# A change to a kernel

A Trainium2 kernel in Tile for eight cores. Each change is traced through the code before it is run; then its result is given, and at the end why.

## The inputs

From the reference program:

~~~python
kernel_name = 'mk_xattn_ffn_d1_seqx_r4_2a7713'
~~~

The reference program's inputs, by name, type and shape, before any split over the cores:

~~~text
x: bfloat16 [2, 1024, 256]
ctx_1024: bfloat16 [2, 64, 256]
L0_xattn_W1: bfloat16 [256, 256]
L0_xattn_b1: bfloat16 [256]
L0_xattn_W2: bfloat16 [256, 256]
L0_xattn_b2: bfloat16 [256]
L0_xattn_gamma: bfloat16 [256]
L0_xattn_beta: bfloat16 [256]
L0_ffn_Wr: bfloat16 [8, 256]
L0_ffn_W1: bfloat16 [8, 1024, 256]
L0_ffn_W2: bfloat16 [8, 256, 512]
~~~

## The kernel

This version passes the check below.

~~~python
from contextlib import ExitStack
from concourse import mybir
from concourse.libnrt import PhysicalAddress, logical_to_physical_core_id
from concourse.kernels.custom_comms.operand import get_peer_info
BF = mybir.dt.bfloat16
F32 = mybir.dt.float32
U32 = mybir.dt.uint32
ACT = mybir.ActivationFunctionType
ALU = mybir.AluOpType
ET = mybir.EngineType
GROUP = [list(range(8))]
NCH = 4
CAP = 128
LIMIT = CAP
def input_shard_spec():
    return {
        "x": (None, ("core_a", "core_b", "hbm"), None),
        "L0_ffn_W1": (("core_a", "core_b", "hbm"), None, None),
        "L0_ffn_W2": (("core_a", "core_b", "hbm"), None, None),
    }
def kernel(tc, ins, outs):
    nc = tc.nc
    V, S, G, T = nc.vector, nc.scalar, nc.gpsimd, nc.tensor
    out = outs[0]
    TT = range(2)
    with ExitStack() as es:
        pool = es.enter_context(tc.sbuf_pool(name="sb", bufs=1))
        wk = es.enter_context(tc.sbuf_pool(name="wk", bufs=2))
        hk = es.enter_context(tc.sbuf_pool(name="hk", bufs=4))
        pp = es.enter_context(tc.psum_pool(name="pp", bufs=8))
        es.enter_context(tc.manual_schedule(engines={ET.PE, ET.DVE, ET.Activation, ET.Pool, ET.SP}))
        def ps(shape, dt=F32):
            return pp.tile(shape, dt, name="ps")
        w1n = pool.tile([128, 8, 256], BF, name="w1n")
        w2n = pool.tile([128, 2, 512], BF, name="w2n")
        x_sb = pool.tile([128, 2, 256], BF, name="x_sb")
        ctx_sb = pool.tile([128, 256], BF, name="ctx_sb")
        w1x = pool.tile([128, 2, 256], BF, name="w1x")
        w2x = pool.tile([128, 2, 256], BF, name="w2x")
        rows = [pool.tile([1, 256], BF, name=f"row{i}") for i in range(4)]
        gb = [pool.tile([128, 256], BF, name=f"gb{i}") for i in range(2)]
        wr_sb = pool.tile([8, 256], BF, name="wr_sb")
        ld = nc.sync.dma_start
        ld(out=x_sb[:], in_=ins["x"].rearrange("t p c -> p t c"))
        nc.scalar.dma_start(out=ctx_sb[:], in_=ins["ctx_1024"].rearrange("b u c -> (b u) c"))
        ld(out=w1n[:], in_=ins["L0_ffn_W1"][0].rearrange("(t p) c -> p t c", p=128))
        ld(out=w2n[:], in_=ins["L0_ffn_W2"][0].rearrange("(t p) f -> p t f", p=128))
        for i, k in enumerate(("gamma", "beta", "b1")):
            ld(out=rows[i][:], in_=ins["L0_xattn_" + k][None, :])
        ld(out=w1x[:], in_=ins["L0_xattn_W1"].rearrange("(t p) c -> p t c", p=128))
        ld(out=rows[3][:], in_=ins["L0_xattn_b2"][None, :])
        ld(out=w2x[:], in_=ins["L0_xattn_W2"].rearrange("(t p) c -> p t c", p=128))
        ones_b = pool.tile([128, 128], BF, name="ones_b")
        V.memset(ones_b[:], 1.0)
        cst = pool.tile([128, 3], F32, name="cst")
        for i, v in enumerate((1.0, -0.5, 0.5)):
            V.memset(cst[:, i:i + 1], v)
        ones_f = pool.tile([128, 128], F32, name="ones_f")
        V.memset(ones_f[:], 1.0)
        warm = pool.tile([128, 1], F32, name="warm")
        S.activation(out=warm[:], in_=cst[:, 0:1], func=ACT.Exp)
        ident = pool.tile([128, 128], BF, name="ident")
        G.affine_select(out=ident[:], in_=ones_b[:], pattern=[[-1, 128]], compare_op=ALU.is_equal, fill=0.0, base=0, channel_multiplier=1)
        tri = pool.tile([128, 128], BF, name="tri")
        G.affine_select(out=tri[:], in_=ones_b[:], pattern=[[1, 128]], compare_op=ALU.is_gt, fill=0.0, base=0, channel_multiplier=-1)
        cum = [pool.tile([128, 128], BF, name=f"cum{t}") for t in TT]
        V.scalar_tensor_tensor(out=cum[0][:], in0=ident[:], scalar=-128.0, in1=tri[:], op0=ALU.mult, op1=ALU.add)
        V.scalar_tensor_tensor(out=cum[1][:], in0=ident[:], scalar=128.0, in1=tri[:], op0=ALU.mult, op1=ALU.subtract)
        G.dma_start(out=wr_sb[:], in_=ins["L0_ffn_Wr"][:, :])
        for i, k in enumerate(("gamma", "beta")):
            G.dma_start(out=gb[i][:], in_=ins["L0_xattn_" + k][None, :].broadcast_to([128, 256]))
        ident_f = pool.tile([128, 128], F32, name="ident_f")
        G.affine_select(out=ident_f[:], in_=ones_f[:], pattern=[[-1, 128]], compare_op=ALU.is_equal, fill=0.0, base=0, channel_multiplier=1)
        iota8 = pool.tile([128, 8], F32, name="iota8")
        G.iota(iota8[:], pattern=[[1, 8]], base=0, channel_multiplier=0, allow_small_or_imprecise_dtypes=True)
        iot = [pool.tile([128, 128], BF, name=f"iot{t}") for t in TT]
        G.iota(iot[0][:], pattern=[[1, 128]], base=-128, channel_multiplier=0, allow_small_or_imprecise_dtypes=True)
        G.iota(iot[1][:], pattern=[[1, 128]], base=1, channel_multiplier=0, allow_small_or_imprecise_dtypes=True)
        D = [dict() for _ in TT]
        def wt(t, key, shape, dt=F32):
            D[t][key] = wk.tile(shape, dt, name=key)
            return D[t][key]
        def bn(t, src, key):
            st = wt(t, key + "st", [128, 6])
            V.bn_stats(out=st[:], in_=src)
        def agg(t, key):
            mv = wt(t, key + "mv", [128, 2])
            V.bn_aggr(out=mv[:], in_=D[t][key + "st"][:])
        def rstd(t, eps, key, dt=F32, power=1):
            ve = wt(t, key + "ve", [128, 1])
            V.tensor_scalar(out=ve[:], in0=D[t][key + "mv"][:, 1:2], scalar1=eps, scalar2=None, op0=ALU.add)
            rs = wt(t, key + "rs", [128, 1], dt)
            G.tensor_tensor(out=rs[:], in0=ve[:], in1=cst[:, power:power + 1], op=ALU.pow)
        def aggr(t, eps, key, *k):
            agg(t, key)
            rstd(t, eps, key, *k)
        mine = [pool.tile([128, 768], BF, name=f"mine{j}") for j in range(NCH)]
        every = [pool.tile([128, 8, 768], BF, name=f"every{j}") for j in range(NCH)]
        own = {}
        cc_es = ExitStack()
        cc1 = cc_es.enter_context(tc.collective(replica_groups=GROUP, shared_outs=[e[:] for e in every], sems=NCH))
        def own_t(j, part):
            if part == 0:
                own[j] = ps([128, 768], BF)
                for ct in range(2):
                    for vg in range(2):
                        o = (ct * 2 + vg) * 128
                        T.transpose(own[j][:, o:o + 128], w1n[:, vg * 4 + j, ct * 128:(ct + 1) * 128], ident[:])
            else:
                for ct in range(2):
                    T.transpose(own[j][:, 512 + ct * 128:512 + (ct + 1) * 128], w2n[:, ct, j * 128:(j + 1) * 128], ident[:])
        def own_send(j):
            cc1.remote_dma_broadcast_einops(every[j][:], mine[j][:], remote_sem=cc1.sems[j], repeat="R p f -> S p R f")
        dm = ps([128, 128])
        def spin(n):
            for _ in range(n):
                T.matmul(dm[:], lhsT=ones_b[:], rhs=ones_b[:], start=True, stop=True)
        x1 = [pool.tile([128, 256], F32, name=f"x1_{t}") for t in TT]
        xb = [pool.tile([128, 256], F32, name=f"xb{t}") for t in TT]
        gbc = pool.tile([128, 2, 2], F32, name="gbc")
        bcol = pool.tile([128, 2], BF, name="bcol")
        b1r = pool.tile([128, 256], BF, name="b1r")
        b2r = pool.tile([128, 256], BF, name="b2r")
        srs = [pool.tile([128, 128], BF, name=f"sr{t}") for t in TT]
        pes = [pool.tile([128, 128], BF, name=f"pe{t}") for t in TT]
        for r in (*pes, b1r, b2r, *srs):
            V.memset(r[:], 0.0)
        gw = pool.tile([128, 2, 8], F32, name="gw")
        wh = pool.tile([128, 2, 2, 8], BF, name="wh")
        xg = [pool.tile([128, 2, 2, CAP], BF, name=f"xg{pr}") for pr in range(4)]
        def attn_y(t):
            d = D[t]
            y = wt(t, "y", [128, 256], BF)
            V.scalar_tensor_tensor(out=y[:], in0=d["va"][:], scalar=d["ri"][:], in1=d["q"][:], op0=ALU.mult, op1=ALU.add)
            p = d["yTp"] = ps([128, 2, 128], BF)
            for ct in range(2):
                T.transpose(p[:, ct, :], y[:, ct * 128:(ct + 1) * 128], ident[:])
            d["yT"] = [wk.tile([128, 128], BF, name=f"yT{ct}") for ct in range(2)]
        def yt(t):
            for ct in range(2):
                S.activation(out=D[t]["yT"][ct][:], in_=D[t]["yTp"][:, ct, :], func=ACT.Copy, scale=gbc[:, 0, ct:ct + 1])
        def attn_h(t):
            d = D[t]
            p = d["hp"] = ps([128, 2, 128])
            for dt in range(2):
                for ct in range(2):
                    T.matmul(p[:, dt, :], lhsT=w1x[:, ct, dt * 128:(dt + 1) * 128], rhs=d["yT"][ct][:], start=(ct == 0 and dt == 0), stop=False, skip_group_check=True)
        def std_row(t):
            d = D[t]
            p = ps([1, 128], BF)
            T.transpose(p[:], d["brs"][:], ident[:])
            d["sr"] = srs[t]
            V.tensor_copy(srs[t][0:1, :], p[:])
        def relu(t):
            d = D[t]
            for dt in range(2):
                T.matmul(d["hp"][:, dt, :], lhsT=b1r[:, dt * 128:(dt + 1) * 128], rhs=d["sr"][:], start=False, stop=True, skip_group_check=True)
            hid = wt(t, "hid", [128, 2, 128], BF)
            S.activation(out=hid[:], in_=d["hp"][:], func=ACT.Relu)
        def z_a(t):
            d = D[t]
            z = d["z"] = ps([128, 256])
            T.matmul(z[:], lhsT=d["sr"][:], rhs=b2r[:], start=True, stop=False)
            for ct in range(2):
                T.matmul(z[:, ct * 128:(ct + 1) * 128], lhsT=d["yT"][ct][:], rhs=ident[:], start=False, stop=False, skip_group_check=True)
        def z_b(t):
            d = D[t]
            for dt in range(2):
                T.matmul(d["z"][:], lhsT=d["hid"][:, dt, :], rhs=w2x[:, dt, :], start=False, stop=(dt == 1))
        def zt_a(t):
            d = D[t]
            zt = d["zT"] = ps([128, 2, 128])
            for ct in range(2):
                T.matmul(zt[:, ct, :], lhsT=b2r[:, ct * 128:(ct + 1) * 128], rhs=d["sr"][:], start=(ct == 0), stop=False, skip_group_check=True)
                T.matmul(zt[:, ct, :], lhsT=ident[:], rhs=d["yT"][ct][:], start=False, stop=False, skip_group_check=True)
        def zt_b(t):
            d = D[t]
            for ct in range(2):
                for dt in range(2):
                    T.matmul(d["zT"][:, ct, :], lhsT=w2x[:, dt, ct * 128:(ct + 1) * 128], rhs=d["hid"][:, dt, :], start=False, stop=(dt == 1), skip_group_check=True)
            zs = wt(t, "zs", [128, 2, 128])
            S.copy(zs[:], d["zT"][:])
        def ve2(t):
            v = wt(t, "ve2", [128, 1])
            V.tensor_scalar(out=v[:], in0=D[t]["bve"][:], scalar1=1e-6, scalar2=None, op0=ALU.mult)
        def stats_z(t):
            d = D[t]
            bn(t, d["z"][:], "c")
            aggr(t, d["ve2"][:], "c")
        def xlogit(t):
            d = D[t]
            p = ps([128, 8])
            n = 0
            for src in (d["xT"], bcol):
                for i in range(2):
                    for ct in range(2):
                        l = src[:, ct, :] if src is not bcol else bcol[:, ct:ct + 1].broadcast_to([128, 128])
                        T.matmul(p[:], lhsT=l, rhs=wh[:, i, ct, :], start=(n == 0), stop=(n == 7))
                        n += 1
            xl = wt(t, "xl", [128, 8])
            S.copy(xl[:], p[:])
        def zlogit(t):
            d = D[t]
            p = d["lgp"] = ps([128, 8])
            for ct in range(2):
                T.matmul(p[:], lhsT=d["zs"][:, ct, :], rhs=gw[:, ct, :], start=(ct == 0), stop=(ct == 1))
        def x1_a(t):
            a = wt(t, "a", [128, 256])
            V.scalar_tensor_tensor(out=a[:], in0=D[t]["z"][:], scalar=D[t]["cmv"][:, 0:1], in1=gb[0][:], op0=ALU.subtract, op1=ALU.mult)
        def x1_b(t):
            d = D[t]
            V.scalar_tensor_tensor(out=x1[t][:], in0=d["a"][:], scalar=d["crs"][:], in1=xb[t][:], op0=ALU.mult, op1=ALU.add)
        def stats_x1(t):
            d = D[t]
            bn(t, x1[t][:], "d")
            aggr(t, 1e-5, "d")
        def norm(t):
            d = D[t]
            nm = wt(t, "nm", [128, 1])
            V.tensor_scalar(out=nm[:], in0=d["dmv"][:, 0:1], scalar1=d["drs"][:], scalar2=-1.0, op0=ALU.mult, op1=ALU.mult)
            xn = wt(t, "xn", [128, 256], BF)
            S.activation(out=xn[:], in_=x1[t][:], func=ACT.Identity, scale=d["drs"][:], bias=nm[:])
        def route(t):
            d = D[t]
            lg = wt(t, "lg", [128, 8])
            V.scalar_tensor_tensor(out=lg[:], in0=d["lgp"][:], scalar=d["crs"][:], in1=d["xl"][:], op0=ALU.mult, op1=ALU.add)
            yield
            m8 = wt(t, "m8", [128, 8])
            V.max(out=m8[:], in_=lg[:])
            yield
            mk = wt(t, "mk", [128, 9], BF)
            V.tensor_scalar(out=mk[:, 0:8], in0=lg[:], scalar1=m8[:, 1:2], scalar2=None, op0=ALU.is_ge)
            p = ps([128, 8])
            T.matmul(p[:], lhsT=cum[t][:], rhs=mk[:, 0:8], start=True, stop=True)
            yield
            pb = wt(t, "pb", [128, 8])
            V.tensor_copy(pb[:], p[:])
            d["sh"] = [wk.tile([128, 2, CAP], BF, name=f"sh{pr}") for pr in range(4)]
            yield
        def onehot(t, e, eng=V):
            eng.tensor_scalar(out=D[t]["sh"][e // 2][:, e % 2, :], in0=iot[t][:], scalar1=D[t]["pb"][:, e:e + 1], scalar2=None, op0=ALU.is_equal)
        def gather(pr):
            p = ps([128, 2, 2, CAP])
            e = pr * 2
            for ct in range(2):
                for t in TT:
                    T.matmul(p[:, ct, :, :], lhsT=D[t]["xn"][:, ct * 128:(ct + 1) * 128], rhs=D[t]["sh"][pr][:], start=(t == 0 and ct == 0), stop=(t == 1), skip_group_check=True)
            S.copy(xg[pr][:], p[:])
        xp = []
        spin(18)
        for t in TT:
            p = ps([128, 2, 128], BF)
            xp.append(p)
            for ct in range(2):
                T.transpose(p[:, ct, :], x_sb[:, t, ct * 128:(ct + 1) * 128], ident[:])
            wt(t, "xT", [128, 2, 128], BF)
        spin(6)
        ks = pool.tile([128, 1], F32, name="ks")
        kj = pool.tile([128, 256], BF, name="kj")
        S.activation(out=kj[:], in_=ctx_sb[:], func=ACT.Copy, scale=1.0 / 256, accum_out=ks[:])
        S.copy(D[0]["xT"][:], xp[0][:])
        S.copy(D[1]["xT"][:], xp[1][:])
        bn(0, x_sb[:, 0, :], "a")
        bn(1, x_sb[:, 1, :], "a")
        aggr(0, 1e-5, "a")
        kc = pool.tile([128, 256], BF, name="kc")
        V.tensor_scalar(out=kc[:], in0=ctx_sb[:], scalar1=ks[:], scalar2=None, op0=ALU.subtract)
        kp = ps([128, 2, 128], BF)
        for ct in range(2):
            T.transpose(kp[:, ct, :], kc[:, ct * 128:(ct + 1) * 128], ident[:])
        spin(4)
        aggr(1, 1e-5, "a")
        kct = [pool.tile([128, 2, 64], BF, name=f"kct{t}") for t in TT]
        for t in TT:
            V.tensor_scalar(out=kct[t][:], in0=kp[:, :, t * 64:(t + 1) * 64], scalar1=1.0 / 16, scalar2=None, op0=ALU.mult)
        ws = [pool.tile([8, 1], F32, name=f"ws{i}") for i in range(2)]
        wj = pool.tile([8, 256], BF, name="wj")
        wc = [pool.tile([8, 256], F32, name=f"wc{i}") for i in range(2)]
        wg = pool.tile([8, 256], F32, name="wg")
        S.activation(out=wj[:], in_=wr_sb[:], func=ACT.Copy, scale=1.0 / 256, accum_out=ws[0][:])
        G.tensor_scalar(out=wc[0][:], in0=wr_sb[:], scalar1=ws[0][:], scalar2=None, op0=ALU.subtract)
        G.tensor_tensor(out=wg[:], in0=wc[0][:], in1=gb[0][0:8, :], op=ALU.mult)
        for t in TT:
            p = D[t]["sc"] = ps([128, 64])
            for ct in range(2):
                T.matmul(p[:], lhsT=D[t]["xT"][:, ct, :], rhs=kct[t][:, ct, :], start=(ct == 0), stop=(ct == 1))
        own_t(0, 0)
        spin(8)
        own_t(0, 1)
        for t in TT:
            mx = wt(t, "mx", [128, 1])
            V.reduce_max(mx[:], D[t]["sc"][:], axis=mybir.AxisListType.X)
        for t in TT:
            d = D[t]
            nb = wt(t, "nb", [128, 1])
            V.tensor_scalar(out=nb[:], in0=d["mx"][:], scalar1=d["ars"][:], scalar2=-1.0, op0=ALU.mult, op1=ALU.mult)
            pe = pes[t]
            sm = wt(t, "sm", [128, 1])
            S.activation(out=pe[:, t * 64:(t + 1) * 64], in_=d["sc"][:], func=ACT.Exp, bias=nb[:], scale=d["ars"][:], accum_out=sm[:])
            wt(t, "pT", [128, 128], BF)
            d["pTp"] = ps([128, 128], BF)
            T.transpose(d["pTp"][:], pe[:], ident[:])
            d["va"] = ps([128, 256])
        def qn(t):
            q = wt(t, "q", [128, 256])
            V.tensor_scalar(out=q[:], in0=x_sb[:, t, :], scalar1=D[t]["amv"][:, 0:1], scalar2=D[t]["ars"][:], op0=ALU.subtract, op1=ALU.mult)
        qn(0)
        qn(1)
        for t in TT:
            ri = wt(t, "ri", [128, 1])
            V.reciprocal(ri[:], D[t]["sm"][:])
            V.tensor_copy(D[t]["pT"][:], D[t]["pTp"][:])
        S.copy(mine[0][:], own[0][:])
        for t in TT:
            T.matmul(D[t]["va"][:], lhsT=D[t]["pT"][:], rhs=kc[:], start=True, stop=True)
        gp = ps([128, 2, 2])
        for i in range(2):
            for ct in range(2):
                T.matmul(gp[:, i, ct:ct + 1], lhsT=rows[i][:, ct * 128:(ct + 1) * 128], rhs=ones_b[0:1, 0:1], start=True, stop=True)
        G.tensor_tensor(out=xb[0][:], in0=x_sb[:, 0, :], in1=gb[1][:], op=ALU.add)
        own_send(0)
        S.activation(out=wj[:], in_=wg[:], func=ACT.Copy, scale=1.0 / 256, accum_out=ws[1][:])
        attn_y(0)
        V.tensor_copy(gbc[:], gp[:])
        V.tensor_copy(bcol[:], gp[:, 1, :])
        own_t(1, 0)
        attn_y(1)
        bn(0, D[0]["y"][:], "b")
        bn(1, D[1]["y"][:], "b")
        agg(0, "b")
        agg(1, "b")
        G.tensor_tensor(out=b2r[0:1, :], in0=rows[1][:], in1=rows[3][:], op=ALU.add)
        G.tensor_scalar(out=wc[1][:], in0=wg[:], scalar1=ws[1][:], scalar2=None, op0=ALU.subtract)
        rstd(0, 1e-6, "b", BF, 2)
        rstd(1, 1e-6, "b", BF, 2)
        yt(0)
        yt(1)
        own_t(1, 1)
        S.copy(mine[1][:], own[1][:])
        p = ps([1, 256])
        T.matmul(p[:], lhsT=ones_b[0:1, 0:1], rhs=rows[2][:], start=True, stop=False)
        for ct in range(2):
            T.matmul(p[:], lhsT=bcol[:, ct:ct + 1], rhs=w1x[:, ct, :], start=False, stop=(ct == 1))
        attn_h(0)
        S.copy(b1r[0:1, :], p[:])
        attn_h(1)
        spin(2)
        std_row(0)
        p = ps([128, 2, 2, 8])
        for i in range(2):
            for ct in range(2):
                T.transpose(p[:, i, ct, :], wc[i][:, ct * 128:(ct + 1) * 128], ident_f[0:8, 0:8])
        std_row(1)
        G.tensor_tensor(out=xb[1][:], in0=x_sb[:, 1, :], in1=gb[1][:], op=ALU.add)
        own_send(1)
        relu(0)
        z_a(0)
        relu(1)
        V.tensor_copy(gw[:], p[:, 1, :, :])
        V.tensor_copy(wh[:, 0, :, :], p[:, 0, :, :])
        V.tensor_tensor(out=wh[:, 1, :, :], in0=p[:, 0, :, :], in1=wh[:, 0, :, :], op=ALU.subtract)
        z_a(1)
        z_b(0)
        zt_a(0)
        z_b(1)
        ve2(0)
        ve2(1)
        stats_z(0)
        x1_a(0)
        stats_z(1)
        zt_b(0)
        zt_a(1)
        zt_b(1)
        xlogit(0)
        xlogit(1)
        own_t(2, 0)
        zlogit(0)
        own_t(2, 1)
        zlogit(1)
        S.activation(out=warm[:], in_=cst[:, 0:1], func=ACT.Silu)
        S.copy(mine[2][:], own[2][:])
        own_t(3, 0)
        own_t(3, 1)
        S.copy(mine[3][:], own[3][:])
        spin(10)
        r0, r1 = route(0), route(1)
        x1_b(0)
        next(r0)
        x1_a(1)
        next(r0)
        bn(0, x1[0][:], "d")
        next(r0)
        x1_b(1)
        agg(0, "d")
        next(r1)
        bn(1, x1[1][:], "d")
        rstd(0, 1e-5, "d")
        next(r1)
        agg(1, "d")
        spin(6)
        next(r0)
        rstd(1, 1e-5, "d")
        own_send(2)
        next(r1)
        spin(10)
        onehot(0, 0)
        onehot(0, 1)
        norm(0)
        next(r1)
        onehot(1, 0)
        onehot(1, 1)
        xn = wt(1, "xn", [128, 256], BF)
        V.tensor_scalar(out=xn[:], in0=x1[1][:], scalar1=D[1]["dmv"][:, 0:1], scalar2=D[1]["drs"][:], op0=ALU.subtract, op1=ALU.mult)
        own_send(3)
        for t in TT:
            for e in (6, 7):
                onehot(t, e, G)
        for e in (2, 4):
            for t in TT:
                for i in range(2):
                    onehot(t, e + i)
        for j in range(NCH):
            cc1.wait_inc(cc1.sems[j], 16, acquire=[every[j][:]])
        cc_es.close()
        gs = pool.tile([128, 8], F32, name="gs")
        shT = [pool.tile([128, 2, 2, 128], BF, name=f"shT{pr}") for pr in range(4)]
        wms = []
        def gates():
            for t in TT:
                d = D[t]
                dl = wt(t, "dl", [128, 1])
                V.tensor_tensor(out=dl[:], in0=d["m8"][:, 1:2], in1=d["m8"][:, 0:1], op=ALU.subtract)
                V.tensor_scalar(out=dl[:], in0=dl[:], scalar1=d["drs"][:], scalar2=0.5, op0=ALU.mult, op1=ALU.mult)
            yield
            for t in TT:
                th = wt(t, "th", [128, 1])
                S.activation(out=th[:], in_=D[t]["dl"][:], func=ACT.Tanh)
            yield
            for t in TT:
                d = D[t]
                w1 = wt(t, "w1", [128, 1])
                V.tensor_scalar(out=w1[:], in0=d["th"][:], scalar1=0.5, scalar2=0.5, op0=ALU.mult, op1=ALU.add)
                k0 = wt(t, "k0", [128, 8])
                V.tensor_scalar(out=k0[:], in0=d["lg"][:], scalar1=d["m8"][:, 0:1], scalar2=d["th"][:], op0=ALU.is_ge, op1=ALU.mult)
            yield
            for t in TT:
                d = D[t]
                wm = wt(t, "wm", [128, 8], BF)
                V.tensor_scalar(out=d["mk"][:, 8:9], in0=d["m8"][:, 2:3], scalar1=d["m8"][:, 1:2], scalar2=256.0, op0=ALU.is_ge, op1=ALU.mult)
                V.scalar_tensor_tensor(out=wm[:], in0=d["mk"][:, 0:8], scalar=d["w1"][:], in1=d["k0"][:], op0=ALU.mult, op1=ALU.subtract)
            yield
            p = ps([128, 9])
            for t in TT:
                T.matmul(p[:], lhsT=ones_b[:], rhs=D[t]["mk"][:], start=(t == 0), stop=(t == 1))
            V.tensor_scalar(out=cnt[:, 0:8], in0=p[:, 0:8], scalar1=p[:, 8:9], scalar2=None, op0=ALU.add)
            V.reduce_max(cnt[:, 8:9], cnt[:, 0:8], axis=mybir.AxisListType.X)
            V.tensor_copy(cnt_i[:], cnt[0:1, :])
            V.tensor_scalar(out=fits[:], in0=cnt[:, 0:8], scalar1=float(LIMIT), scalar2=None, op0=ALU.is_le)
            yield
            slot_gates()
            yield
            over.append(tokens(8))
            yield
        cnt = pool.tile([128, 9], F32, name="cnt")
        cnt_i = pool.tile([1, 9], mybir.dt.int32, name="cnt_i")
        fits = pool.tile([128, 8], F32, name="fits")
        over = []
        def tokens(e):
            return nc.values_load(cnt_i[0:1, e:e + 1], engines=[ET.PE, ET.DVE, ET.Activation], min_val=0, max_val=131072)
        def dense():
            xT = pool.tile([128, 2, 256], BF, name="xnT")
            wd = [pool.tile([128, 8], F32, name=f"wd{t}") for t in TT]
            for t in TT:
                d = D[t]
                p = ps([128, 2, 128], BF)
                for ct in range(2):
                    T.transpose(p[:, ct, :], d["xn"][:, ct * 128:(ct + 1) * 128], ident[:])
                V.tensor_copy(xT[:, :, t * 128:(t + 1) * 128], p[:])
                i8 = pool.tile([128, 8], U32, name=f"i8{t}")
                V.max_index(out=i8[:], in_max=d["m8"][:], in_values=d["lg"][:])
                i8f = pool.tile([128, 2], F32, name=f"i8f{t}")
                V.tensor_copy(i8f[:], i8[:, 0:2])
                w0 = pool.tile([128, 1], F32, name=f"w0{t}")
                V.tensor_scalar(out=w0[:], in0=d["th"][:], scalar1=-0.5, scalar2=0.5, op0=ALU.mult, op1=ALU.add)
                wa = pool.tile([128, 8], F32, name=f"wa{t}")
                V.tensor_scalar(out=wa[:], in0=iota8[:], scalar1=i8f[:, 0:1], scalar2=w0[:], op0=ALU.is_equal, op1=ALU.mult)
                V.tensor_scalar(out=wd[t][:], in0=iota8[:], scalar1=i8f[:, 1:2], scalar2=d["w1"][:], op0=ALU.is_equal, op1=ALU.mult)
                V.tensor_tensor(out=wd[t][:], in0=wd[t][:], in1=wa[:], op=ALU.add)
            def up(e, j):
                h = hd[j % 3]
                for vg in (1, 0):
                    for ct in range(2):
                        o = (ct * 2 + vg) * 128
                        T.matmul(h[:, vg, :], lhsT=every[j][:, e, o:o + 128], rhs=xT[:, ct, :], start=(ct == 0), stop=(ct == 1))
                sg = sgd[j]
                S.activation(out=sg[:], in_=h[:, 1, :], func=ACT.Silu)
                V.tensor_tensor(out=acd[j][:], in0=h[:, 0, :], in1=sg[:], op=ALU.mult)
            def down(e, j):
                for t in TT:
                    T.matmul(yd[:, t, :], lhsT=acd[j][:, t * 128:(t + 1) * 128], rhs=every[j][:, e, 512:768], start=(j == 0 and t == 0), stop=(j == NCH - 1), skip_group_check=True)
                if j == NCH - 1:
                    for t in TT:
                        V.scalar_tensor_tensor(out=x1[t][:], in0=yd[:, t, :], scalar=wd[t][:, e:e + 1], in1=x1[t][:], op0=ALU.mult, op1=ALU.add)
            for e in range(8):
                ne = tokens(e)
                with tc.If(ne > LIMIT, preferred_fallthrough_block=False):
                    for j in range(NCH + 2):
                        if j < NCH:
                            up(e, j)
                        if j >= 2:
                            down(e, j - 2)
        def slot_gates():
            p = ps([128, 8])
            for e in range(8):
                for t in TT:
                    T.matmul(p[:, e:e + 1], lhsT=D[t]["sh"][e // 2][:, e % 2, :], rhs=D[t]["wm"][:, e:e + 1], start=(t == 0), stop=(t == 1))
            V.tensor_tensor(out=gs[:], in0=p[:], in1=fits[:], op=ALU.mult)
        def slot_transpose(pr):
            p = ps([128, 2, 2, 128], BF)
            for t in TT:
                for i in range(2):
                    T.transpose(p[:, t, i, :], D[t]["sh"][pr][:, i, :], ident[:])
            V.tensor_copy(shT[pr][:], p[:])
        yb = [ps([128, 2, 256]) for _ in range(3)]
        yp = [yb[e // 2][:, e % 2, :] for e in range(6)] + [ps([128, 256])[:] for _ in range(2)]
        steps = [(j, pr) for j in range(NCH) for pr in range(4)]
        acts = {}
        def first(k):
            j, pr = steps[k]
            ev = every[j]
            h = ps([128, 2, 2, CAP])
            for vg in (1, 0):
                for i in range(2):
                    for ct in range(2):
                        o = (ct * 2 + vg) * 128
                        T.matmul(h[:, vg, i, :], lhsT=ev[:, pr * 2 + i, o:o + 128], rhs=xg[pr][:, ct, i, :], start=(ct == 0), stop=(ct == 1))
            sg = hk.tile([128, 2, CAP], BF, name="sg")
            S.activation(out=sg[:], in_=h[:, 1, :, :], func=ACT.Silu)
            ac = acts[k] = hk.tile([128, 2, CAP], BF, name="ac")
            V.tensor_tensor(out=ac[:], in0=h[:, 0, :, :], in1=sg[:], op=ALU.mult)
        def second(k):
            j, pr = steps[k]
            for i in range(2):
                T.matmul(yp[pr * 2 + i], lhsT=acts[k][:, i, :], rhs=every[j][:, pr * 2 + i, 512:768], start=(j == 0 and (i == 0 or pr == 3)), stop=(j == NCH - 1), skip_group_check=True)
        acc = None
        ys = [pool.tile([128, 256], BF, name=f"ys{e}") for e in range(8)]
        def combine(pr):
            es2 = (2 * pr, 2 * pr + 1)
            for e in es2:
                if pr == 2 or e == 7:
                    V.tensor_scalar(out=ys[e][:], in0=yp[e], scalar1=gs[:, e:e + 1], scalar2=None, op0=ALU.mult)
                else:
                    S.activation(out=ys[e][:], in_=yp[e], func=ACT.Copy, scale=gs[:, e:e + 1])
        def scatter(pr, t):
            for e in (2 * pr, 2 * pr + 1):
                T.matmul(acc[t][:], lhsT=shT[pr][:, t, e % 2, :], rhs=ys[e][:], start=(e == 0), stop=(e == 7), skip_group_check=True)
        n = len(steps)
        g = gates()
        slot_transpose(0)
        gather(0)
        gather(1)
        slot_transpose(1)
        for k in range(n + 2):
            if k < n:
                first(k)
            if k < 2:
                gather(k + 2)
            if k >= 2:
                second(k - 2)
            if k > 1:
                next(g, None)
            if k in (9, 10):
                slot_transpose(k - 7)
            if k == n:
                acc = [ps([128, 256]) for _ in TT]
            if k >= n - 2:
                combine(k - (n - 2))
                if k == n:
                    scatter(0, 0)
        for pr in range(1, 4):
            scatter(pr, 0)
        for pr in range(4):
            scatter(pr, 1)
        hd = [ps([128, 2, 256]) for _ in range(3)]
        yd = ps([128, 2, 256])
        sgd = [pool.tile([128, 256], BF, name=f"sgd{j}") for j in range(NCH)]
        acd = [pool.tile([128, 256], BF, name=f"acd{j}") for j in range(NCH)]
        with tc.If(over[0] > LIMIT, preferred_fallthrough_block=False):
            dense()
        o_sb = [pool.tile([128, 256], BF, name=f"o{t}") for t in TT]
        o_in = [pool.tile([128, 8, 256], BF, name=f"oin{t}") for t in TT]
        ov = out.rearrange("t (r p) c -> p t r c", p=128)
        def at(arm, r):
            k = logical_to_physical_core_id(arm.logical - arm.logical % 8 + r, arm.node_id_4, trn_type="TRN2")
            return PhysicalAddress.from_phys(k, node_id=arm.node_id_4)
        def total(t):
            V.tensor_tensor(out=o_sb[t][:], in0=acc[t][:], in1=x1[t][:], op=ALU.add)
        with tc.collective(replica_groups=GROUP, shared_outs=[o[:] for o in o_in], sems=2) as cc:
            for arm in tc.SwitchCoreId([ET.Pool, ET.SP, ET.DVE], n=256):
                r = arm.logical % 8
                to = get_peer_info(arm.pa, at(arm, 0))
                n_in = sum(get_peer_info(at(arm, q), at(arm, 0)).peer_dma_mask.bit_count() for q in range(1, 8))
                if not r:
                    cc.wait_entry_barrier(synchronizes=[o[:] for o in o_in])
                for t in TT:
                    total(t)
                    if r:
                        cc.remote_dma(o_in[t][:, r, :], o_sb[t][:], remote_sem=cc.sems[t], pid=to.peer_pid, routing_id=to.peer_routing_id, dma_engine_mask=to.peer_dma_mask)
                    else:
                        nc.sync.dma_start(out=ov[:, t, 0, :], in_=o_sb[t][:])
                if not r:
                    for t in TT:
                        cc.wait_inc(cc.sems[t], n_in, acquire=[o_in[t][:]])
                        nc.sync.dma_start(out=ov[:, t, 1:8, :], in_=o_in[t][:, 1:8, :])
~~~

## The check

Each version is built for the chip and then run in the instruction-level simulator with its race detector on. The run must end, and the outputs must be finite and agree with the reference within bounds. A version can fail by a data race, a semaphore race, a deadlock, NaN or inf, wrong values, a read of memory that it has not written, or a refusal by the build. The simulator fills memory that was never written with NaN and refuses most reads of bytes that still belong to an earlier tile. Tile gives a tile its slot at its first write; tiles of one tag take their slots in the order in which the code first writes them, while other ready work may be reordered; a deadlock over slots is found when the kernel is built.

## Change 1, to the kernel above

~~~diff
--- before.py
+++ after.py
@@ -76,6 +76,12 @@
         iot = [pool.tile([128, 128], BF, name=f"iot{t}") for t in TT]
         G.iota(iot[0][:], pattern=[[1, 128]], base=-128, channel_multiplier=0, allow_small_or_imprecise_dtypes=True)
         G.iota(iot[1][:], pattern=[[1, 128]], base=1, channel_multiplier=0, allow_small_or_imprecise_dtypes=True)
+        cen0 = pool.tile([128, 256], BF, name="cenb")
+        V.memset(cen0[:], -1.0 / 256)
+        cen = [pool.tile([128, 256], BF, name=f"cen{ct}") for ct in range(2)]
+        for ct in range(2):
+            G.affine_select(out=cen[ct][:], in_=cen0[:], pattern=[[1, 256]], compare_op=ALU.not_equal, fill=255.0 / 256, base=-128 * ct, channel_multiplier=-1)
+        ceng = [pool.tile([128, 256], BF, name=f"ceng{ct}") for ct in range(2)]
         D = [dict() for _ in TT]
         def wt(t, key, shape, dt=F32):
             D[t][key] = wk.tile(shape, dt, name=key)
@@ -178,8 +184,15 @@
             for ct in range(2):
                 for dt in range(2):
                     T.matmul(d["zT"][:, ct, :], lhsT=w2x[:, dt, ct * 128:(ct + 1) * 128], rhs=d["hid"][:, dt, :], start=False, stop=(dt == 1), skip_group_check=True)
+            zb = wt(t, "zb", [128, 2, 128], BF)
+            S.copy(zb[:], d["zT"][:])
             zs = wt(t, "zs", [128, 2, 128])
             S.copy(zs[:], d["zT"][:])
+        def zgamma(t):
+            d = D[t]
+            p = d["zg"] = ps([128, 256])
+            for ct in range(2):
+                T.matmul(p[:], lhsT=d["zb"][:, ct, :], rhs=ceng[ct][:], start=(ct == 0), stop=(ct == 1))
         def ve2(t):
             v = wt(t, "ve2", [128, 1])
             V.tensor_scalar(out=v[:], in0=D[t]["bve"][:], scalar1=1e-6, scalar2=None, op0=ALU.mult)
@@ -204,12 +217,9 @@
             p = d["lgp"] = ps([128, 8])
             for ct in range(2):
                 T.matmul(p[:], lhsT=d["zs"][:, ct, :], rhs=gw[:, ct, :], start=(ct == 0), stop=(ct == 1))
-        def x1_a(t):
-            a = wt(t, "a", [128, 256])
-            V.scalar_tensor_tensor(out=a[:], in0=D[t]["z"][:], scalar=D[t]["cmv"][:, 0:1], in1=gb[0][:], op0=ALU.subtract, op1=ALU.mult)
         def x1_b(t):
             d = D[t]
-            V.scalar_tensor_tensor(out=x1[t][:], in0=d["a"][:], scalar=d["crs"][:], in1=xb[t][:], op0=ALU.mult, op1=ALU.add)
+            V.scalar_tensor_tensor(out=x1[t][:], in0=d["zg"][:], scalar=d["crs"][:], in1=xb[t][:], op0=ALU.mult, op1=ALU.add)
         def stats_x1(t):
             d = D[t]
             bn(t, x1[t][:], "d")
@@ -324,6 +334,7 @@
         V.tensor_copy(gbc[:], gp[:])
         V.tensor_copy(bcol[:], gp[:, 1, :])
         own_t(1, 0)
+        own_t(2, 0)
         attn_y(1)
         bn(0, D[0]["y"][:], "b")
         bn(1, D[1]["y"][:], "b")
@@ -336,6 +347,7 @@
         yt(0)
         yt(1)
         own_t(1, 1)
+        own_t(2, 1)
         S.copy(mine[1][:], own[1][:])
         p = ps([1, 256])
         T.matmul(p[:], lhsT=ones_b[0:1, 0:1], rhs=rows[2][:], start=True, stop=False)
@@ -343,7 +355,10 @@
             T.matmul(p[:], lhsT=bcol[:, ct:ct + 1], rhs=w1x[:, ct, :], start=False, stop=(ct == 1))
         attn_h(0)
         S.copy(b1r[0:1, :], p[:])
+        S.copy(mine[2][:], own[2][:])
         attn_h(1)
+        for ct in range(2):
+            V.tensor_tensor(out=ceng[ct][:], in0=cen[ct][:], in1=gb[0][:], op=ALU.mult)
         spin(2)
         std_row(0)
         p = ps([128, 2, 2, 8])
@@ -353,6 +368,7 @@
         std_row(1)
         G.tensor_tensor(out=xb[1][:], in0=x_sb[:, 1, :], in1=gb[1][:], op=ALU.add)
         own_send(1)
+        own_send(2)
         relu(0)
         z_a(0)
         relu(1)
@@ -366,52 +382,39 @@
         ve2(0)
         ve2(1)
         stats_z(0)
-        x1_a(0)
         stats_z(1)
         zt_b(0)
         zt_a(1)
         zt_b(1)
+        zgamma(0)
         xlogit(0)
+        zlogit(0)
+        zgamma(1)
         xlogit(1)
-        own_t(2, 0)
-        zlogit(0)
-        own_t(2, 1)
         zlogit(1)
         S.activation(out=warm[:], in_=cst[:, 0:1], func=ACT.Silu)
-        S.copy(mine[2][:], own[2][:])
         own_t(3, 0)
         own_t(3, 1)
-        S.copy(mine[3][:], own[3][:])
         spin(10)
         r0, r1 = route(0), route(1)
         x1_b(0)
+        bn(0, x1[0][:], "d")
+        x1_b(1)
+        bn(1, x1[1][:], "d")
+        aggr(0, 1e-5, "d")
+        aggr(1, 1e-5, "d")
+        for _ in range(3):
+            next(r0)
+            next(r1)
+        spin(10)
+        norm(0)
         next(r0)
-        x1_a(1)
-        next(r0)
-        bn(0, x1[0][:], "d")
-        next(r0)
-        x1_b(1)
-        agg(0, "d")
-        next(r1)
-        bn(1, x1[1][:], "d")
-        rstd(0, 1e-5, "d")
-        next(r1)
-        agg(1, "d")
-        spin(6)
-        next(r0)
-        rstd(1, 1e-5, "d")
-        own_send(2)
-        next(r1)
-        spin(10)
         onehot(0, 0)
         onehot(0, 1)
-        norm(0)
         next(r1)
         onehot(1, 0)
         onehot(1, 1)
-        xn = wt(1, "xn", [128, 256], BF)
-        V.tensor_scalar(out=xn[:], in0=x1[1][:], scalar1=D[1]["dmv"][:, 0:1], scalar2=D[1]["drs"][:], op0=ALU.subtract, op1=ALU.mult)
-        own_send(3)
+        norm(1)
         for t in TT:
             for e in (6, 7):
                 onehot(t, e, G)
@@ -419,6 +422,10 @@
             for t in TT:
                 for i in range(2):
                     onehot(t, e + i)
+        gather(0)
+        gather(1)
+        S.copy(mine[3][:], own[3][:])
+        own_send(3)
         for j in range(NCH):
             cc1.wait_inc(cc1.sems[j], 16, acquire=[every[j][:]])
         cc_es.close()
@@ -557,8 +564,6 @@
         n = len(steps)
         g = gates()
         slot_transpose(0)
-        gather(0)
-        gather(1)
         slot_transpose(1)
         for k in range(n + 2):
             if k < n:
~~~

### Trace

1. The hunks, in order.
 - H1: new `pool` tiles `cen0` (tag "cenb"), `cen0/1` and `ceng0/1`, all [128,256] BF; one V memset and two G `affine_select`.
 - H2: `zt_b` also copies `zT` to `zb` (BF, `wk`); new `zgamma` with one `ps` tile.
 - H3: `x1_a` is removed; `x1_b` reads `d["zg"]` in PSUM.
 - H4, H5: `own_t(2, 0)` and `own_t(2, 1)` move up.
 - H6: `S.copy(mine[2])` moves up; `ceng` is written on V.
 - H7: `own_send(2)` moves up.
 - H8: x1, stats and route are reordered, with `zgamma` calls; `norm(1)` replaces the V form of `xn`; `spin(6)` is dropped.
 - H9, H10: `gather(0)`, `gather(1)`, `S.copy(mine[3])` and `own_send(3)` sit before the waits; the old gather calls go.

2. H1, contents. For partition p and column j the affine value is `-128*ct - p + j`. With `compare_op=ALU.not_equal` the input -1/256 stays where it is nonzero, and 255/256 fills where j = 128·ct + p. For ct=0, p=0 that is column 0; for ct=1, p=0 column 128; for ct=1, p=127 column 255. So `cen` stacked is I − 1/256, row block ct. Both constants are exact in bf16 (255 needs eight significand bits). `cen0` is written whole by V before G reads it. The operands are SBUF, which GpSimd can reach. The names "cenb", "cen0", "cen1" differ, so with bufs=1 no two share a slot.

3. H6, `ceng`. `V.tensor_tensor(out=ceng[ct][:], in0=cen[ct][:], in1=gb[0][:], op=ALU.mult)` reads `gb[0]`, filled by the G DMA near the top, and `cen` from G. Both inputs start at partition 0, so the start quadrants agree. Column j gets gamma[j] on every row, which is the layout needed.

4. H2, the arithmetic. `zT[:, ct, :]` holds channels ct·128.. on partitions and tokens on columns. `lhsT=d["zb"][:, ct, :]` is [channel, token] and `rhs=ceng[ct][:]` is [channel, out channel]. Two matmuls, start at ct=0 and stop at ct=1, sum over 256 channels: zg[tok, j] = gamma[j]·(z[tok, j] − mean). That is the old `a`. The output is [128,256] F32, 1024 bytes, within a bank. Both operands are BF.

5. Does bf16 z hurt the values? `zb` rounds z to about 2^-9 relative, and the diagonal of `ceng` rounds likewise. The affected path is x1, which ends in BF `o_sb`. The sensitive part is routing: `lg` comes from `lgp`, and `zlogit` still uses `zs` in F32 with `gw` in F32, while `crs` still comes from `z`. Thus top-2 choices do not move. A large mean against the spread would amplify rounding, but z is built from a centred y plus the small FFN and bias terms. The bounds themselves are not printed; the added error is of the same size as the existing bf16 roundings.

6. H3, operand legality. `x1_b` has one PSUM tensor input (`zg`), one SBUF input (`xb[t]`) and a pointer scalar `crs`. The Trainium skill's PSUM page allows VectorE at most one tensor input from PSUM, and here there is exactly one. All reads of `d["a"]` and both calls of `x1_a` are gone. `cmv` is still read by `rstd` through column 1.

7. H4–H6, slots of "ps" (8). Could the longer life of `own[2]` close a cycle? Count tiles needed past each first write.
 - `own[1]`: dm, va1, yTp0, own1 = 4.
 - `own[2]`: 5.
 - yTp1 in `attn_y(1)`: va1 has been read, so dm, yTp0, own1, own2, yTp1 = 5.
 - The [1,256] tile: yTp0/1 freed by `yt`, own1 by its S copy; dm, own2, p = 3.
 - hp0: 4.
 - After `S.copy(mine[2])`, hp1: dm, hp0, hp1 = 3.
 - First `std_row`: 4; wc transposes: 4; second `std_row`: 5.
 No point reaches 8, and each release stands earlier in code than the allocation that could need it.

8. H8, slots. After `stats_z(1)` neither z tile has a reader left.
 - zT1: dm, zT1 = 2.
 - zg0: 2; xlogit tile 3, released by `S.copy(xl[:], p[:])`.
 - lgp0: 3; zg1: 4; xlogit: 5; lgp1: dm, zg0, lgp0, zg1, lgp1 = 5.
 - own3: 6.
 - Route's third step: zg0/1 read by `x1_b`, lgp0/1 by the first step; dm, own3, p0, p1 = 4.
 - The gathers: dm ended with the last `spin(10)`, p0/p1 with `pb`; own3 plus one or two.
 Again below 8.

9. H8, generator positions. The three-trip loop gives lg, m8, then mk with the matmul. The fourth `next(r0)` writes `pb` and binds `sh` before `onehot(0, 0)`; the fourth `next(r1)` does so before `onehot(1, 0)`. `norm(1)` writes `D[1]["xn"]` from x1[1], `dmv` and `drs`, all from `aggr(1, 1e-5, "d")` above. `wk` tags receive one tile per t against bufs=2, `zb` included.

10. H9, reads of the earlier gathers. `gather(0)` reads `sh[0]` (onehots 0 and 1 for both t) and `xn` of both t. `gather(1)` reads `sh[1]`; the loop `for e in (2, 4)` writes experts 2 and 3 at e=2. All are earlier in code and tracked by tile. `gather(2)` and `gather(3)` stay in the main loop and read `sh[2]` (written at e=4) and `sh[3]` (G, experts 6 and 7). Each `xg[pr]` is written once.

11. Queue cycles around the sends. S: `mine[2]` needs `own_t(2, 1)`, which PE reaches after `own_t(1, 1)`; that needs no later G work. G: `own_send(1)`, then `own_send(2)`, after `xb[1]`; the data for both are from S copies that precede `relu(0)`. At the end, S copies xg0, xg1, then `mine[3]`; PE's gathers need V and S work only, since G's experts 6 and 7 belong to `sh[3]`. `own_send(3)` follows on G. No arrow points back.

12. Semaphores. Each send still names its own `cc1.sems[j]`, each sent once, before the loop `cc1.wait_inc(cc1.sems[j], 16, ...)` and `cc_es.close()`. Order 0, 1, 2, 3 is kept, and no wait can be met by another send. `mine[j]` is written once and never reused.

13. PSUM accumulation. `own_t(2, 0)` and `own_t(2, 1)` have other matmuls between them, but those write other banks. By the PSUM page a two-byte transpose clears its bank's bits and overwrites; nothing accumulates in `own[2]`, so the gap is harmless. `zgamma` owns its bank, and its group is closed before `xlogit` begins.

14. Main loop. It starts with `own[3]` already copied and the two early gather tiles freed, so its slot demand is no higher than before. SBUF growth is five tiles of 512 bytes plus 1024 for `zb`, less 2048 for `a`: 1.5 KiB.

15. Weighing. No certain fault appears. The riskiest new access is `x1_b` reading `zg`, whose chain of `cen`, `ceng` and `zb` is written in full before `zgamma(0)`. The remaining doubts are the bf16 rounding of z against unprinted bounds, and the builder's handling of two back-to-back broadcasts. The forecast is a pass.

Verdict before the run: it passes the check (chance of passing: 84 in 100).

### Result

The version passed the check.

## Why change 1 passed

A near version deadlocked:

~~~text
concourse.bass_interp.DeadlockException: Deadlock detected!
Tile cen0_162 (needed by I-164, InstTensorScalarAffineSelect from kernel.py::83) is waiting for a slot of tag 'cen0' (without tag= or offset=, a tile's tag is its name) of pool 'sb' (bufs=1); all of that tag's slots are held by cen0_160.
If the tiles on a line above must be live at the same time, raise bufs= for their tag or give some of them another tag.
Core 0, ins I-169, InstRegisterMove from kernel.py::83 deadlocked waiting for instruction I-164, InstTensorScalarAffineSelect from kernel.py::83 to start in instruction I-169
[cut]
~~~

From that version to this one:

~~~diff
--- before.py
+++ after.py
@@ -77,5 +77,5 @@
         G.iota(iot[0][:], pattern=[[1, 128]], base=-128, channel_multiplier=0, allow_small_or_imprecise_dtypes=True)
         G.iota(iot[1][:], pattern=[[1, 128]], base=1, channel_multiplier=0, allow_small_or_imprecise_dtypes=True)
-        cen0 = pool.tile([128, 256], BF, name="cen0")
+        cen0 = pool.tile([128, 256], BF, name="cenb")
         V.memset(cen0[:], -1.0 / 256)
         cen = [pool.tile([128, 256], BF, name=f"cen{ct}") for ct in range(2)]
~~~

The place most likely to break is the pair of `affine_select` calls. Each reads `cen0[:]` while writing `cen[ct][:]`, so the constant must outlive the first write of `cen[0]`. The name `"cenb"` gives the constant a tag apart from `f"cen{ct}"`, that is `cen0` and `cen1`. Each then has its own slot in `pool`, where `bufs=1`.

The near version named the constant `"cen0"`, the same tag as `cen[0]`. Its message says tile cen0_162, needed by I-164, `InstTensorScalarAffineSelect`, waits for tag 'cen0' whose only slot is held by cen0_160. The constant can release that slot only after both selects have read it, and the first select, which writes `cen[0]`, cannot start without the slot: a cycle of one instruction with itself. The rule, that an unnamed tag is the tile's name, stands in the message; the single slot is in the code. The two versions differ in that one name.

The rest holds too. `zgamma` reproduces the removed product, up to bf16 rounding, with centred columns times gamma, `x1_b` has only `zg` from PSUM, as the PSUM page requires, and `lg` still rests on F32 `zs` and `gw`.

The trace in hindsight. The forecast was right. Step 2 decided it: it set "cenb", "cen0" and "cen1" side by side and concluded that with `bufs=1` no two share a slot, the very point where the near version fails. Steps 9 and 11 hold a slip that changes no conclusion. Step 9 takes `x1[1]` from `aggr`, but `x1_b(1)` writes it. Step 11 says that the early gathers need V and S work only, but the `pow` that `rstd` puts on G makes `crs` and `drs`, on which `pb` and `xn` rest; that G work stands ahead of `own_send(3)` in the code, so no cycle arises. Recounted: growth is 5·512 + 1024 − 2048 = 1536 bytes, as step 14 says; the slot peaks of five and six in steps 7 and 8 stand under 8. Step 5 traces x1 only to `o_sb` and leaves out that it also feeds `xn` and `drs`; its bounds are unprinted, and the pass settles the rounding for these inputs. The doubt over two adjacent broadcasts is settled in the simulator only; a chip run is not run.

To carry over. When a change adds tiles whose names come from an f-string, expand the names and compare them with every other name in that pool: with `bufs=1`, a source and the destination written from it must not share a tag.
